# A change to a kernel

A Trainium2 kernel in raw Bass. Each change is traced through the code before it is run; then its result is given, and at the end why.

## The inputs

From the reference program:

~~~python
kernel_name = 'mk_seq_postln_d2_jaxref_r8_347a53'
~~~

The reference program's inputs, by name, type and shape:

~~~text
L0_attn_x: float32 [16, 256, 128]
L0_attn_ln1_g: float32 [128]
L0_attn_ln1_b: float32 [128]
L0_attn_w_qkv: float32 [128, 384]
L0_attn_b_qkv: float32 [384]
L0_attn_w_out: float32 [128, 128]
L0_attn_b_out: float32 [128]
L0_attn_ln2_g: float32 [128]
L0_attn_ln2_b: float32 [128]
L0_attn_w1: float32 [128, 512]
L0_attn_b1: float32 [512]
L0_attn_w2: float32 [512, 128]
L0_attn_b2: float32 [128]
L0_ffn_gate_weight: float32 [8, 128]
L0_ffn_w1: float32 [8, 512, 128]
L0_ffn_b1: float32 [8, 512]
L0_ffn_w2: float32 [8, 128, 512]
L0_ffn_b2: float32 [8, 128]
L1_attn_Wq: float32 [128, 128]
L1_attn_Wk: float32 [128, 128]
L1_attn_Wv: float32 [128, 128]
L1_attn_Wo: float32 [128, 128]
L1_attn_bo: float32 [128]
L1_ffn_gate_w: float32 [128, 8]
L1_ffn_w1: float32 [8, 128, 512]
L1_ffn_b1: float32 [8, 512]
L1_ffn_w2: float32 [8, 512, 128]
L1_ffn_b2: float32 [8, 128]
~~~

## The kernel

This version passes the check below. Parts that the changes do not touch are left out, as marked.

~~~python
import concourse.bass as bass
from concourse import mybir
from contextlib import ExitStack
P = 128
NB, TB, C = 16, 256, 128
T = NB * TB
NT = T // P
H, HD = 16, 8
BK = 64
E, F = 8, 512
FB = F // P
CT = 512
NC_ = T // CT
EPS = 1e-5
# ... lines 15 to 37 left out
class Tally:
    def __init__(self, eng, sem, per, b):
        self.eng, self.sem, self.per, self.b, self.n = eng, sem, per, b, 0
    def inc(self, ins):
        ins.then_inc(self.sem, 1)
        self.n += 1
    def wait(self):
        self.eng.wait_ge(self.sem, self.b * self.per + self.n)
    def link(self, ins):
        self.inc(ins)
        self.wait()
class Turn:
    def __init__(self, i, off):
        self.n, self.p, self.half = i * 2 + off, off % 2, i + off // 2
        self.first = isinstance(i, int) and i * 2 + off < 1
        self.early = isinstance(i, int) and i * 2 + off < 2
def wait(eng, sem, value):
    if isinstance(value, int) and value <= 0:
        return
    eng.wait_ge(sem, value)
def settle(eng, passed):
    eng.sem_inc(passed, 1)
# ... lines 60 to 67 left out
    def sb(self, name, shape, dt=F32):
        return self.ctx.enter_context(self.nc.sbuf_tensor(f"{self.tag}__{name}", shape, dt))
    def ps(self, name, shape, dt=F32):
        return self.ctx.enter_context(self.nc.psum_tensor(f"{self.tag}__{name}", shape, dt))
    def sem(self, name):
        self.sems.append(self.nc.alloc_semaphore(f"{self.tag}__{name}"))
        return self.sems[-1]
# ... lines 75 to 90 left out
def unpacked(m, name):
    dt, parts = PACKS[name]
    whole = m.sb(name, [P, sum(numbers(shape) for _, shape in parts)], dt)
    at, views = 0, {}
    for part, shape in parts:
        v = whole[:, at:at + numbers(shape)]
        at += numbers(shape)
        if len(shape) == 2:
            v = v.rearrange("p (a b) -> p a b", a=shape[0])
        if len(shape) == 3:
            v = v.rearrange("p (a b c) -> p a b c", a=shape[0], b=shape[1])
        views[part] = v
    return whole, views
# ... lines 104 to 122 left out
def attention_0(nc, d, keep, rows):
    with ExitStack() as ctx:
        m = Mem(nc, ctx, "a")
        (a32, f32), (a16, f16), (abf, bf16) = (unpacked(m, n) for n in ("a32", "a16", "abf"))
# ... lines 127 to 129 left out
        ident, ident16, identb, causal = keep["ident"], f16["ident16"], bf16["identb"], bf16["causal"]
        bo = m.sb("bo", [P, P])
# ... lines 132 to 136 left out
        mv = m.sb("mv", [P, 2, 2])
        half = m.sb("half", [P, 2])
        rstd = m.sb("rstd", [P, 2])
        hn = m.sb("hn", [P, 2, C])
# ... lines 141 to 143 left out
        low = m.sb("low", [P, 2, TB], F16)
# ... lines 145 to 155 left out
        S = m.ps("S", [P, 2, 512])
# ... lines 157 to 159 left out
        WA = m.ps("WA", [P, 512])
        WB = m.ps("WB", [P, 512])
        MT = MI[:, 0:256].bitcast(F16).rearrange("p (a b) -> p a b", a=4)
        loaded = m.sem("loaded")
        cleared = m.sem("cleared")
# ... lines 165 to 167 left out
        var_done = m.sem("var_done")
        rstd_done = m.sem("rstd_done")
        pool_ln = m.sem("pool_ln")
        passed_pool, passed_dve = m.sem("passed_pool"), m.sem("passed_dve")
        hn_done = m.sem("hn_done")
        lift_full, lift_free = m.sem("lift_full"), m.sem("lift_free")
        qk_full, low_done = m.sem("qk_full"), m.sem("low_done")
        proj_full, proj_free = m.sem("proj_full"), m.sem("proj_free")
        vproj_full, va_done = m.sem("vproj_full"), m.sem("va_done")
        out_full = m.sem("out_full")
        high_done = m.sem("high_done")
# ... lines 179 to 186 left out
        causal_done = m.sem("causal_done")
        pv_done = m.sem("pv_done")
        ot_free = m.sem("ot_free")
# ... lines 190 to 196 stand in the diff
        scale = float(HD) ** -0.5
        block = ctx.enter_context(nc.Block())
# ... lines 199 to 211 stand in the diff
                    sp.wait_ge(hn_done, i // 5 + 1)
                sp.dma_start(blanks[:, i], blank[:]).then_inc(blanked, 16)
# ... lines 214 to 220 stand in the diff
            pool.memset(mpad[:], 0.0).then_inc(cleared, 1)
            pool.wait_ge(cleared, 1)
            for v in va:
                pool.memset(v[:, :, :, HD:HD + 1], 1.0).then_inc(cleared, 1)
            pool.wait_ge(cleared, 4)
# ... lines 226 to 237 stand in the diff
                        ins = pool.tensor_tensor(keep["xs"][:, 2 * n + a, :], x[:, 2 * n + a, :], bo[:], ALU.add)
                    ins.then_inc(xb_done, 1)
                if what == "weights":
                    for u in (2 * k, 2 * k + 1):
                        pool.wait_ge(exp_done, n * 8 + u + 1)
                        settle(pool, passed_pool)
                        v = pt[:, u % 4, :].rearrange("p (a i) -> p a i", a=8)
                        pool.affine_select(out=v, in_=v, compare_op=ALU.is_ge, fill=0.0, base=BK,
                                           pattern=[[0, 8], [1, BK]],
                                           channel_multiplier=-1).then_inc(causal_done, 1)
# ... lines 248 to 256 stand in the diff
                        ins = act.activation(hT[:, BK:BK + TB], WA[:, 0:TB], ACT.Identity, scale=g1, bias=s1)
                    if n >= 4:
                        ins = act.activation(aT[:], WA[:, TB:2 * TB], ACT.Copy)
                    ins.then_inc(lift_free, 1)
                if what == "qk":
# ... lines 262 to 265 left out
                    ins.then_inc(high_done, 1)
                if what == "proj":
                    act.wait_ge(proj_full, n * 4 + k + 1)
# ... lines 269 to 277 left out
                if what == "weights":
                    for u in (2 * k, 2 * k + 1):
                        act.wait_ge(st_full, n * 8 + u + 1)
                        wait(act, pv_done, n * 8 + u - 3)
                        act.activation(pt[:, u % 4, :], ST[:, u % 2, :], ACT.Exp, scale=scale).then_inc(exp_done, 1)
                if what == "copy":
                    act.wait_ge(pv_done, n * 8 + 4 * k + 4)
                    wait(act, back_full, n * 2 - 1 + k)
                    act.activation(ots[:, k, :], OT[:], ACT.Copy).then_inc(ot_free, 1)
# ... lines 287 to 295 stand in the diff
                    t = Tally(dve, ln, 3, n)
                    for a in range(2):
                        t.inc(dve.bn_stats(st[:, a, :], x[:, 2 * n + a, :]))
                    t.wait()
                    settle(dve, passed_dve)
                    t.inc(dve.bn_aggr(mv[:, 0, :], st[:, 0, :]))
                    dve.bn_aggr(mv[:, 1, :], st[:, 1, :]).then_inc(var_done, 1)
                if what == "norm":
                    wait(dve, lift_full, n)
                    dve.wait_ge(rstd_done, n + 1)
                    dve.tensor_scalar(hn[:, 0, :], x[:, 2 * n, :], mv[:, 0, 0:1], rstd[:, 0:1],
                                      ALU.subtract, ALU.mult)
                    dve.tensor_scalar(hn[:, 1, :], x[:, 2 * n + 1, :], mv[:, 1, 0:1], rstd[:, 1:2],
                                      ALU.subtract, ALU.mult).then_inc(hn_done, 1)
                if what == "low":
                    dve.wait_ge(high_done, n + 1)
                    for a in range(2):
                        ins = dve.scalar_tensor_tensor(out=low[:, a, :], in0=WA[:, a * TB:(a + 1) * TB],
# ... lines 314 to 327 left out
                if what == "mpad":
                    dve.wait_ge(s_free, n * 8 + 4 * k + 4)
                    wait(dve, mt_full, n * 2 - 1 + k)
                    t = Tally(dve, mx_own, 2, n)
# ... lines 332 to 340 left out
                if what == "back":
                    o4 = MI[:].rearrange("p (g a e) -> p g a e", g=4, e=32)
                    dve.wait_ge(back_full, n * 2 + k + 1)
                    t = Tally(dve, norm_own, 2, n)
# ... lines 345 to 347 left out
                    ins = dve.tensor_tensor(ob[n % 2][:, k, :].rearrange("p (a g e) -> p g a e", a=4, g=4),
                                            o4[:, :, :, 0:HD], rc4[:, :, :, None].to_broadcast([P, 4, 4, HD]),
                                            ALU.mult)
                    ins.then_inc(back_free, 1)
                if what == "output":
                    dve.wait_ge(out_full, n + 1)
                    dve.wait_ge(xb_done, n + 1)
                    t = Tally(dve, x1_own, 1, n)
                    x1, xs = keep["x1"][:, 2 * n:2 * n + 2, :], keep["xs"][:, 2 * n:2 * n + 2, :]
                    t.inc(dve.tensor_tensor(x1, WB[:, 0:TB].rearrange("p (t c) -> p t c", t=2), xs, ALU.add))
                    t.wait()
                    dve.tensor_tensor(xs, x1, x[:, 2 * n:2 * n + 2, :], ALU.add).then_inc(x1_done, 1)
# ... lines 360 to 367 stand in the diff
            def step(what, n, k):
                if what == "lift":
                    wait(pe, lift_free, n)
                    wait(pe, proj_free, min(n * 4 - 1, NB * 4))
                    if n < NB:
                        pe.wait_ge(hn_done, n + 1)
                        for a in range(2):
                            ins = pe.transpose(WA[:, a * P:(a + 1) * P], hn[:, a, :], ident[:])
                    if n >= 4:
                        pe.wait_ge(back_free, n * 2 - 6)
                        for a in range(2):
                            ins = pe.transpose(WA[:, TB + a * P:TB + (a + 1) * P], ob[n % 2][:, a, :], ident[:])
                    ins.then_inc(lift_full, 1)
                if what == "qk":
                    pe.wait_ge(lift_free, n + 1)
                    pe.matmul(WA[:, 0:TB], wq[:], hT[:, BK:BK + TB], start=True, stop=True)
# ... lines 384 to 389 stand in the diff
                        wait(pe, x1_done, n - 3)
                    wait(pe, proj_free, n * 4 + k - 1 if k > 1 else 0)
                    for a in range(2):
                        dst, g, w = (WA, WB)[k % 2][:, a * TB:(a + 1) * TB], 2 * (k % 2) + a, k // 2
                        pe.matmul(dst, spread[:, 2 * w, g, :], high[:, w, :], start=True, stop=False)
                        ins = pe.matmul(dst, spread[:, 2 * w + 1, g, :], low[:, w, :], start=False, stop=True)
                    ins.then_inc(proj_full, 1)
# ... lines 397 to 449 left out
                if what == "back":
                    pe.wait_ge(ot_free, n * 2 + k + 1)
                    mi_taken(min(n * 2 + 3 + k, 2 * NB), n * 2 + k)
                    for a in range(4):
                        ins = pe.transpose(MI[:, a * P:(a + 1) * P], ots[:, k, a * P:(a + 1) * P], ident[:])
                    ins.then_inc(back_full, 1)
                if what == "output":
                    pe.wait_ge(lift_free, n + 5)
# ... lines 458 to 464 left out
M_JOBS = NC_
PAIRS_0 = NC_ * E
JOBS = M_JOBS + PAIRS_0
# ... lines 468 to 474 stand in the diff
    return ("m", s, 0) if s < M_JOBS else ("e", (s - M_JOBS) // E, (s - M_JOBS) % E)
def is_pair(s):
    return M_JOBS <= s < JOBS
# ... lines 478 to 491 left out
def places_0():
    order = [j for _, j in folds_0()]
    chunk = lambda j: job(j)[1]
    place = {j: k for k, j in enumerate(order)}
    opens = {j for k, j in enumerate(order) if all(chunk(i) != chunk(j) for i in order[:k])}
    closes = {j: s for k, (s, j) in enumerate(folds_0()) if all(chunk(i) != chunk(j) for i in order[k + 1:])}
    ended = {s + 1: chunk(j) for j, s in closes.items()}
    return place, opens, set(closes), ended
def uses_0(ended):
# ... lines 501 to 512 left out
            left.append(("sum", s - COUNT_0))
        if s == COUNT_0 + ROUNDS + 2:
            left.append(("gates", 0))
    return {u: k for k, u in enumerate(left)}, {u: k for k, u in enumerate(right)}
# ... lines 517 to 528 stand in the diff
        accm = m.sb("accm", [P, 2, CT])
        acc = m.sb("acc", [P, NC_, CT])
        tmp = m.sb("tmp", [P, CT])
        b2s = m.sb("b2s", [P, E])
        half = m.sb("half", [P, 4])
# ... lines 534 to 537 left out
        mv = m.sb("mv", [P, 4, 2])
        rstd = m.sb("rstd", [P, 4])
        r = m.sb("r", [P, 4, C])
# ... lines 541 to 547 stand in the diff
        Ls = m.sb("Ls", [P, N])
        below = m.sb("below", [P, 3, N])
        ones = m.sb("ones", [P, P])
# ... lines 551 to 558 left out
        add = m.sb("add", [P, 1], U32)
        kth = m.sb("kth", [P, 1])
        gt = m.sb("gt", [P, N])
        gT = m.sb("gT", [P, 2, P])
        HB = m.ps("HB", [P, 4, CT])
# ... lines 564 to 576 stand in the diff
        left, right = uses_0(ended)
        order = [j for _, j in folds_0()]
        xa, xs, x1, ident = keep["xa"], keep["xs"], keep["x1"], keep["ident"]
        def toks(c):
            return slice(c * CT, (c + 1) * CT)
        def tiles(c):
            return slice(4 * c, 4 * c + 4)
        def weights_of(s):
            kind, _, e = job(s)
# ... lines 586 to 596 stand in the diff
            eng.wait_ge(s_["qb_full"], right[use] + 1)
# ... lines 598 to 609 stand in the diff
            sp.wait_ge(s_["sent"], 16)
            for k, j in enumerate(order):
                _, c, e = job(j)
                wait(sp, s_["g_used"], k - G_RING + 1)
                sp.dma_start(G[:, k % G_RING], gates[e:e + 1, toks(c)].to_broadcast([P, CT])
                             ).then_inc(s_["g_in%d" % (k % G_RING)], 16)
        @block.gpsimd
        def _(pool):
            pool.memset(half[:], -0.5).then_inc(s_["half_set"], 1)
            pool.wait_ge(s_["half_set"], 1)
            done = 0
            for s in range(BEGIN, END):
                c = s + 2
                if 0 <= c < M_JOBS:
                    pool.wait_ge(s_["xh0_done"], c + 1)
                    pool.tensor_tensor(xl[:, toks(c)], h2[:], xh[:, toks(c)], ALU.subtract).then_inc(s_["xl0_done"], 1)
                if 0 <= s - 1 < M_JOBS or s in ended:
                    pool.wait_ge(s_["var_done"], done + 1)
                    settle(pool, s_["passed_pool"])
                    t = Tally(pool, s_["pool1"], 1, done)
                    t.link(pool.tensor_scalar(rstd[:], mv[:, :, 1], EPS, 1.0, ALU.add, ALU.mult))
                    pool.tensor_tensor(rstd[:], rstd[:], half[:], ALU.pow).then_inc(s_["rstd_done"], 1)
                    done += 1
                c = s + 4
                if 0 <= c < M_JOBS:
                    pool.wait_ge(s_["var0_done"], c + 1)
                    settle(pool, s_["passed_pool"])
                    t = Tally(pool, s_["pool0"], 1, c)
                    t.link(pool.tensor_scalar(rstd0[:], mv0[:, :, 1], EPS, 1.0, ALU.add, ALU.mult))
                    pool.tensor_tensor(rstd0[:], rstd0[:], half[:], ALU.pow).then_inc(s_["rstd0_done"], 1)
                c = s - 2
                if 0 <= c < M_JOBS:
                    pool.wait_ge(s_["xh1_done"], c + 1)
                    pool.tensor_tensor(xl[:, toks(c)], xT[:], xh[:, toks(c)], ALU.subtract).then_inc(s_["xl1_done"], 1)
        @block.scalar
        def _(act):
            act.wait_ge(s_["loaded"], 16)
            def hidden(j):
# ... lines 648 to 650 left out
                for f in range(FB):
                    act.wait_ge(s_["h_full"], 4 * j + f + 1)
                    wait(act, s_["lo%d_done" % (f // 2)], j - 1)
                    at = weights_of(j) * FB + f
# ... lines 655 to 661 left out
            def split(j):
                act.wait_ge(s_["wl%d" % (j % 2)], 32 * (j // 2 + 1))
# ... lines 664 to 666 left out
                ins.then_inc(s_["w_high"], 1)
            for s in range(BEGIN, END):
# ... lines 669 to 675 left out
                if 0 <= c < M_JOBS:
                    right_full(act, "lift", c)
                    wait(act, s_["xl0_done"], c)
# ... lines 679 to 681 left out
                    act.activation(xh[:, toks(c)], h2[:], ACT.Copy).then_inc(s_["xh0_done"], 1)
# ... lines 683 to 687 left out
                if 0 <= c < M_JOBS:
# ... lines 689 to 692 left out
                    act.activation(xT[:], QB[:], ACT.Copy).then_inc(s_["qb_free"], 1)
                    act.wait_ge(s_["qb_free"], right[("turn", c)] + 1)
                    act.activation(xh[:, toks(c)], xT[:], ACT.Copy).then_inc(s_["xh1_done"], 1)
# ... lines 696 to 698 left out
        def _(dve):
# ... lines 700 to 705 left out
            def low(j, i):
# ... lines 707 to 778 left out
            for s in range(BEGIN, END):
# ... lines 780 to 788 left out
                if 0 <= c < M_JOBS:
                    if c:
                        right_full(dve, "lift", c - 1)
                    dve.wait_ge(s_["rstd0_done"], c + 1)
                    for a in range(4):
                        ins = dve.tensor_scalar(hn[:, a, :], x1[:, 4 * c + a, :], mv0[:, a, 0:1], rstd0[:, a:a + 1],
                                                ALU.subtract, ALU.mult)
                        ins.then_inc(s_["hn_done"], 1) if a == 3 else first.inc(ins)
# ... lines 797 to 813 left out
                if post:
# ... lines 815 to 825 left out
                    for a in range(4):
                        ins = dve.bn_aggr(mv[:, a, :], st[:, a, :])
                        ins.then_inc(s_["var_done"], 1) if a == 3 else norms.inc(ins)
# ... lines 829 to 831 left out
                if 0 <= c < M_JOBS:
# ... lines 833 to 836 left out
                    for a in range(4):
                        ins = dve.bn_aggr(mv0[:, a, :], st0[:, a, :])
                        ins.then_inc(s_["var0_done"], 1) if a == 3 else first.inc(ins)
                if post:
                    c = post[1]
                    closed += 1
                    dve.wait_ge(s_["rstd_done"], closed)
# ... lines 844 to 847 left out
                if s == BEGIN + 1 or 0 <= s - 5 < E:
                    j = 0 if s == BEGIN + 1 else s - 4
                    e = (j + E) % (E + 1)
                    dve.wait_ge(s_["w_high"], j + 1)
# ... lines 852 to 855 left out
                    ins.then_inc(s_["w_done"], 1)
                    if j == 0:
                        dve.wait_ge(s_["loaded"], 16)
# ... lines 859 to 862 left out
        def _(pe):
# ... lines 864 to 867 left out
            def hidden(j):
                kind, c, e = job(j)
                pe.wait_ge(s_["xl0_done" if kind == "m" else "xl1_done"], c + 1)
                pe.wait_ge(s_["w_done"], 1 if kind == "m" else e + 2)
# ... lines 872 to 892 left out
            for s in range(BEGIN, END):
# ... lines 894 to 920 left out
                if 0 <= c < M_JOBS:
                    wait(pe, s_["qb_free"], right[("lift", c)])
                    pe.wait_ge(s_["hn_done"], c + 1)
# ... lines 924 to 959 left out
def blocks_1(nc, m, d, keep, rows, parts, out, banks, att):
    SS, BA, BB, BC, BD = banks
    c32, f32 = unpacked(m, "c32")
    estart, before, steps, number, lane = (f32[n] for n in ("estart", "before", "steps", "number", "lane"))
    xa, base, G, ident, ident16 = keep["xa"], keep["base"], keep["G"], keep["ident"], keep["ident16"]
# ... lines 965 to 989 left out
    which = m.sb("which", [P, 2, 2])
# ... lines 991 to 995 left out
    NG = NT // 4
# ... lines 997 to 999 left out
    mv = [m.sb(f"mv{q}", [P, 4, 2]) for q in range(NG)]
    rstd = [m.sb(f"rstd{q}", [P, 4]) for q in range(NG)]
    shift = [m.sb(f"shift{q}", [P, 4]) for q in range(NG)]
    half = m.sb("half", [P, 4])
    TP = [v[:, 0:BLOCK].bitcast(F16).rearrange("p (i t) -> p i t", i=2) for v in (BA, BB)]
    HB = SS[:].rearrange("p (k i) (f t) -> p k i f t", k=2, f=2)
    YB = [v[:, 0:2 * P].rearrange("p (a c) -> p a c", a=2) for v in (BC, BD)]
# ... lines 1007 to 1019 left out
    def fetch(eng, k):
        for p in range(RING):
            eng.wait_ge(s["scat%d" % p], 32 * ((NBLK - p + RING - 1) // RING))
        for q in range(NG):
            eng.dma_start(yb[q][:, k], both[:, k, 4 * q:4 * q + 4, :]).then_inc(s["got%d" % q], 16)
    loads = [(c32[:], d["c32"]), (b1[:], d["e1_b1"]), (b2[:], d["e1_b2"])]
    def early(sp):
        for dst, src in loads:
            sp.dma_start(dst, src).then_inc(s["loaded"], 16)
    def sync(sp):
        sp.wait_ge(s["table_done"], 1)
        for b in range(NBLK):
            wait(sp, s["tp_full"], b - XIN + 1)
            wait(sp, s["dest_done"], b - XIN + 1)
            at = sp.value_load(row_at[0:1, b:b + 1], min_val=0, max_val=NROWS - BLOCK)
            if b == 0:
                for p in range(SENT):
                    sp.wait_ge(att["sent%d" % p], NB // 2 // SENT * 128)
# ... lines 1038 to 1040 left out
        for q in range(NG):
            sp.wait_ge(s["xo_done"], q + 1)
            sp.dma_start(out[:, 4 * q:4 * q + 4, :], xo[q][:]).then_inc(s["stored"], 16)
        sp.wait_ge(s["stored"], 16 * NG)
    def normal(pool, q):
        pool.wait_ge(s["var_done"], q + 1)
# ... lines 1047 to 1049 left out
        pool.tensor_tensor(rstd[q][:], rstd[q][:], half[:], ALU.pow).then_inc(s["rstd_done"], 1)
    def gpsimd(pool):
        pool.memset(half[:], -0.5).then_inc(s["half_set"], 1)
        pool.wait_ge(s["half_set"], 1)
# ... lines 1054 to 1062 left out
    def scalar(act):
# ... lines 1064 to 1085 left out
        act.wait_ge(s["loaded"], 16 * len(loads))
# ... lines 1087 to 1105 left out
    def moved(dve, q):
        dve.wait_ge(s["rstd_done"], q + 1)
        dve.scalar_tensor_tensor(out=shift[q][:], in0=mv[q][:, :, 0], scalar=-1.0, in1=rstd[q][:],
                                 op0=ALU.mult, op1=ALU.mult).then_inc(s["shift_done"], 1)
    def vector(dve):
        settle(dve, s["dve_out"])
        dve.wait_ge(s["loaded"], 16 * len(loads))
# ... lines 1113 to 1128 left out
        c.link(dve.scalar_tensor_tensor(out=first[:], in0=eb[:], scalar=float(ROWS_OF), in1=inside[:],
                                        op0=ALU.mult, op1=ALU.add))
# ... lines 1131 to 1167 left out
        for q in range(NG):
# ... lines 1169 to 1174 left out
            for a in range(4):
                ins = dve.bn_aggr(mv[q][:, a, :], st[q % 2][:, a, :])
                ins.then_inc(s["var_done"], 1) if a == 3 else c.inc(ins)
# ... lines 1178 to 1180 left out
    def tensor(pe):
# ... lines 1182 to 1190 left out
        def hidden(b):
# ... lines 1192 to 1194 left out
            for f in range(FB):
                if f % 2 == 0:
                    wait(pe, s["gelu_done"], 2 * b - 3 + f // 2)
                dst, cut = HB[:, b % 2, f // 2, f % 2], ds(at[b] + f * P, P)
# ... lines 1199 to 1203 left out
        def down(b):
# ... lines 1205 to 1207 left out
            for a in range(2):
                dst, t = YB[p][:, a], slice(a * P, (a + 1) * P)
                for f in range(FB):
                    cut = ds(at[b] + f * P, P)
                    pe.matmul(dst, hh[p][:, f, t], w2h[:, cut], start=(f == 0), stop=False)
                    pe.matmul(dst, hh[p][:, f, t], w2l[:, cut], start=False, stop=False)
                    ins = pe.matmul(dst, hl[p][:, f, t], w2h[:, cut], start=False, stop=(f == FB - 1))
# ... lines 1215 to 1217 left out
        for h in range(2):
            ins = pe.transpose(GT[:, h], G[:, 16 * h:16 * h + 16].rearrange("p t e -> p (t e)"), ident[:])
# ... lines 1220 to 1232 left out
        pe.wait_ge(s["loaded"], 16 * len(loads))
        for q in range(NG):
# ... lines 1235 to 1242 left out
            pe.matmul(SUM[q][:], ident[:], xa[:, 4 * q:4 * q + 4, :].rearrange("p a c -> p (a c)"), start=False, stop=False)
        for q in range(NG):
            pe.wait_ge(s["got%d" % q], 32)
            for k in range(2):
                ins = pe.matmul(SUM[q][:], ident[:], yb[q][:, k].rearrange("p a c -> p (a c)"), start=False, stop=(k == 1))
            ins.then_inc(s["sum_full"], 1)
    return early, sync, gpsimd, scalar, vector, tensor
# ... lines 1250 to 1262 stand in the diff
        ks = [m.sb(f"ks{p}", [P, TB], F16) for p in range(3)]
        va = [m.sb(f"va{p}", [P, 2, LH, 32]) for p in range(3)]
        gv = m.sb("gv", [P, 2, GW + 1])
# ... lines 1266 to 1285 left out
        half = m.sb("half", [P, 2])
        r = m.sb("r", [P, 2, C])
        st = m.sb("st", [P, 2, 6])
        mv = m.sb("mv", [P, 2, 2])
        rstd = m.sb("rstd", [P, 2])
# ... lines 1291 to 1310 left out
        base, G = keep["base"], keep["G"]
        share = w1.shape[1] // NB
        stage = m.sb("stage", [P, 2, 2, share])
        split_to = ((w1, keep["w1h"], keep["w1l"]), (w2, keep["w2h"], keep["w2l"]))
        SS = m.ps("SS", [P, LH, 512])
        BA, BB, BC, BD = (m.ps(n, [P, 512]) for n in ("BA", "BB", "BC", "BD"))
# ... lines 1317 to 1323 stand in the diff
                 "r_own var_done pool_ln rstd_done xn_done high_rows rows_done lg_own lg_done ld_done le_done rank_own "
                 "eq_done rank_done chosen_done gk_done sc_own slot_done words_done scaled "
                 "passed_pool passed_dve landed0 landed1 split_high split_low")
        s = {n: m.sem(n) for n in names.split()}
        for p in range(SENT):
            s["sent%d" % p] = m.sem("sent%d" % p)
        def row_free(eng, q):
            wait(eng, s["sent%d" % (q % SENT)], q // SENT * 128)
# ... lines 1332 to 1350 stand in the diff
                    wait(sp, s["split_low"], n - 1)
                    for a, (src, _, _) in enumerate(split_to):
                        sp.dma_start(stage[:, n % 2, a],
                                     src[:, n * share:(n + 1) * share]).then_inc(s["landed%d" % (n % 2)], 16)
            parts_1(step)
            sync(sp)
        @block.gpsimd
        def _(pool):
            pool.memset(half[:], -0.5)
# ... lines 1360 to 1363 left out
            pool.memset(mpad[:], 0.0).then_inc(s["cleared"], 1)
            pool.wait_ge(s["cleared"], 1)
            for v in va:
                pool.memset(v[:, :, :, HD:HD + 1], 1.0).then_inc(s["cleared"], 1)
            pool.memset(gv[:, :, GW:GW + 1], 1.0).then_inc(s["cleared"], 1)
            for w in words:
                pool.memset(w[:, :, C + 5], 0.0)
            pool.memset(chosen[:, 4], 0.0).then_inc(s["cleared"], 1)
            ready(pool)
            def step(what, n):
                if what == "bias":
                    pool.wait_ge(s["lift_full"], n + 1)
                    for a in range(2):
                        ins = pool.tensor_tensor(xa[:, 2 * n + a, :], xa[:, 2 * n + a, :], bo[:], ALU.add)
                    ins.then_inc(s["xb_done"], 1)
                if what == "split":
                    pool.wait_ge(s["split_high"], n + 1)
                    for a, (_, w_high, w_low) in enumerate(split_to):
                        cut = slice(n * share, (n + 1) * share)
                        ins = pool.tensor_tensor(w_low[:, cut], stage[:, n % 2, a], w_high[:, cut], ALU.subtract)
# ... lines 1384 to 1400 left out
                if what == "join" and n < NB + 4:
                    n = n - 4
                    pool.wait_ge(s["var_done"], n + 1)
# ... lines 1404 to 1406 left out
                    pool.tensor_tensor(rstd[:], rstd[:], half[:], ALU.pow).then_inc(s["rstd_done"], 1)
# ... lines 1408 to 1417 left out
        def _(act):
            ready(act)
            def step(what, n):
                if what == "lift":
                    act.wait_ge(s["lift_full"], n + 1)
                    act.activation(xT[:], BA[:, 0:TB], ACT.Copy).then_inc(s["lift_free"], 1)
                if what == "project":
                    act.wait_ge(s["proj_full"], n + 1)
                    wait(act, s["low_done"], n)
                    act.activation(high[:, 0], BA[:, 0:TB], ACT.Copy)
                    act.activation(high[:, 1], BA[:, TB:2 * TB], ACT.Identity,
                                   bias=cols[:, 0:1]).then_inc(s["high_done"], 1)
# ... lines 1430 to 1432 left out
                if what == "weights":
                    act.wait_ge(s["st_full"], n + 1)
                    wait(act, s["pv_full"], n)
                    act.activation(pt[:], SS[:, :, 0:3 * P], ACT.Exp, scale=scale).then_inc(s["exp_done"], 1)
                if what == "features":
                    wait(act, s["kf_done"], n)
                    wait(act, s["pv_full"], n - 2)
                    for a, bank in enumerate((BC, BD)):
# ... lines 1441 to 1445 left out
                        act.activation(ke[:, a], kn[:, a], ACT.Exp).then_inc(s["ke_done"], 1)
                    wait(act, s["qt_full"], n)
                    act.activation(qe[:], qd[:], ACT.Exp).then_inc(s["qe_done"], 1)
                if what == "lower":
                    act.wait_ge(s["lower_full"], n - 3)
# ... lines 1451 to 1454 left out
                    ins.then_inc(s["lower_free"], 1)
# ... lines 1456 to 1468 left out
                if what == "split":
                    act.wait_ge(s["landed%d" % (n % 2)], 32 * (n // 2 + 1))
                    act.activation(stage[:, n % 2], stage[:, n % 2], ACT.Copy, scale=WS).then_inc(s["scaled"], 1)
# ... lines 1472 to 1475 left out
                if what == "rank":
                    act.wait_ge(s["ld_done"], n + 1)
                    act.activation(le[:], ld[:], ACT.Exp).then_inc(s["le_done"], 1)
# ... lines 1479 to 1481 left out
        def _(dve):
            ready(dve)
            def step(what, n):
                if what == "low":
                    dve.wait_ge(s["high_done"], n + 1)
# ... lines 1487 to 1542 left out
                if what == "linear":
                    dve.wait_ge(s["lin_full"], n + 1)
                    wait(dve, s["lower_full"], n)
# ... lines 1546 to 1556 left out
                if what == "join":
                    dve.wait_ge(s["join_full"], n - 3)
# ... lines 1559 to 1570 left out
                    ins.then_inc(s["join_free"], 1)
                    dve.wait_ge(s["join_free"], n - 3)
                    if n < NB + 4:
# ... lines 1574 to 1579 left out
                        dve.bn_aggr(mv[:, 1, :], st[:, 1, :]).then_inc(s["var_done"], 1)
                if what == "norm":
                    dve.wait_ge(s["rstd_done"], n + 1)
# ... lines 1583 to 1632 left out
        def _(pe):
            ready(pe)
            def step(what, n):
                if what == "lift":
                    wait(pe, s["low_done"], min(n, NB))
                    wait(pe, s["lower_free"], min(n - 3, NB + 1))
                    wait(pe, s["lift_free"], n)
                    for a in range(2):
                        ins = pe.transpose(BA[:, a * P:(a + 1) * P], xa[:, 2 * n + a, :], ident[:])
                    ins.then_inc(s["lift_full"], 1)
                if what == "project":
                    pe.wait_ge(s["lift_free"], n + 1)
                    pe.matmul(BA[:, 0:TB], wql[:], xT[:], start=True, stop=True)
                    pe.matmul(BA[:, TB:2 * TB], wkl[:], xT[:], start=True, stop=True).then_inc(s["proj_full"], 1)
# ... lines 1647 to 1718 left out
                if what == "back":
                    wait(pe, s["q2_done"], min(n + 2, NB))
                    wait(pe, s["join_free"], n)
                    pe.wait_ge(s["ots_done"], n + 1)
                    for k in range(2):
                        ins = pe.transpose(BB[:, k * P:(k + 1) * P], ots[:, k * P:(k + 1) * P], ident[:])
                    ins.then_inc(s["back_full"], 1)
                if what == "lower":
                    wait(pe, s["low_done"], min(n, NB))
                    wait(pe, s["lower_free"], n - 4)
                    if n < NB + 4:
                        pe.wait_ge(s["ob_done"], n - 3)
                        pe.wait_ge(s["lin_done"], n - 3)
                        for a in range(2):
                            ins = pe.transpose(BA[:, a * P:(a + 1) * P], ob[:, a, :], ident[:])
                    if n >= 5:
                        pe.wait_ge(s["xn_done"], n - 4)
                        for a in range(2):
                            ins = pe.transpose(BA[:, TB + a * P:TB + (a + 1) * P], xa[:, 2 * (n - 5) + a, :], ident[:])
                    ins.then_inc(s["lower_full"], 1)
                if what == "join":
                    wait(pe, s["q2_done"], min(n - 1, NB))
                    wait(pe, s["ob_done"], min(n - 3, NB))
                    wait(pe, s["join_free"], n - 4)
                    pe.wait_ge(s["lower_free"], min(n - 3, NB + 1))
# ... lines 1744 to 1747 left out
                    if n >= 7 and n % 2:
# ... lines 1749 to 1752 left out
                        for a in range(4):
                            ins = pe.matmul(BB[:, at + (a + 1) * E:at + 5 * E].rearrange("p (a e) -> p a e", e=E), ones[:],
                                            chosen[:, a:a + 1].to_broadcast([P, 4 - a, E]), start=False,
# ... lines 1756 to 1760 left out
                    ins.then_inc(s["join_full"], 1)
            parts_1(step)
            tensor(pe)
def program(nc, d, out):
    gates0 = nc.dram_tensor("gates0", [E, T], F32, kind="Internal").ap()
    rows = nc.dram_tensor("rows", [NROWS, ROW], F32, kind="Internal").ap()
    parts = nc.dram_tensor("parts", [2 * T, C], F32, kind="Internal").ap()
    with ExitStack() as ctx:
# ... lines 1769 to 1776 stand in the diff
        with ExitStack() as c2:
# ... lines 1778 to 1784 stand in the diff
    lead = w.shape[:-1]
    out = np.zeros(lead + (rows, 4, 32), w.dtype)
    v = w.reshape(lead + (rows, 4, HD))
# ... lines 1788 to 1790 left out
def constants():
# ... lines 1792 to 1794 left out
    c["ident"] = np.eye(P, dtype=np.float32)
# ... lines 1796 to 1816 left out
    c["tok"] = (np.arange(NT)[None, :] * P + np.arange(P)[:, None]).astype(np.float32)
# ... lines 1818 to 1827 left out
    low = np.zeros((P, 2), np.float32)
    for g in range(4):
        low[32 * g + 16:32 * g + 24, 0] = -1.0
        low[32 * g + 8:32 * g + 16, 1] = -1.0
# ... lines 1832 to 1906 left out
~~~

## The check

Each version is built for the chip and then run in the instruction-level simulator with its race detector on. The run must end, and the outputs must be finite and agree with the reference within bounds. A version can fail by a data race, a semaphore race, a deadlock, NaN or inf, wrong values, a read of memory that it has not written, or a refusal by the build. The simulator fills memory that was never written with NaN and refuses most reads of bytes that still belong to an earlier tile. The race detector takes semaphore waits and drains, with what follows from them, as order. Queue order serves between TensorE's matmuls and transposes, except in the row-tile case below; on another engine it does not order a compute instruction's write after an earlier compute instruction's read, whatever the distance. It also counts as data races, when nothing orders them, two engines on one PSUM bank and 32-partition quadrant, reads included; two matmuls from different row tiles of one tiling mode into one bank and quadrant; and two Pool instructions in which different Q7 cores both read or both write the same 16 partitions, the cores being counted from each operand's start partition. A wait on an engine's compute instruction covers its earlier compute instructions. Most reads of SBUF or PSUM bytes last written under another tensor's name are refused, padding included.

## Change 1, to the kernel above

~~~diff
--- before.py
+++ after.py
@@ -190,7 +190,9 @@
         norm_own = m.sem("norm_own")
         x1_own = m.sem("x1_own")
         x1_done = m.sem("x1_done")
-        LOADS = 10
+        LOADS = 8
+        first_in, half_set, warm = m.sem("first_in"), m.sem("half_set"), m.sem("warm")
+        scrap = m.sb("scrap", [P, 2])
         def rows_landed(eng, n):
             eng.wait_ge(x_first if n < 2 else x_rest, 16)
         g1, s1 = cols[:, 0:1], cols[:, 1:2]
@@ -199,13 +201,16 @@
         @block.sync
         def _(sp):
             sp.dma_start(x[:, 0:4, :], d["x"][:, 0:4, :]).then_inc(x_first, 16)
-            for dst, src in ((a32[:], d["a32"]), (ident[:], d["ident"]), (a16[:], d["a16"]), (abf[:], d["abf"]),
+            for dst, src in ((ident[:], d["ident"]), (a32[:], d["a32"])):
+                sp.dma_start(dst, src).then_inc(first_in, 16)
+            for dst, src in ((a16[:], d["a16"]), (abf[:], d["abf"]),
                              (bo[:], d["b_out"].to_broadcast([P, C])), (bv[:], d["b_v"]),
                              (ks[0][:, :, 0:BK], d["kpad"]), (ks[1][:, :, 0:BK], d["kpad"]),
                              (ks[2][:, :, 0:BK], d["kpad"]),
                              (keep["gate0"][:], d["gate0"])):
                 sp.dma_start(dst, src).then_inc(loaded, 16)
             sp.dma_start(x[:, 4:NT, :], d["x"][:, 4:NT, :]).then_inc(x_rest, 16)
+            keep["fetch_dense"](sp)
             sp.wait_ge(blank_set, 1)
             for i in range(BLANKS * NC_):
                 if i % 5 == 0:
@@ -214,7 +219,15 @@
             sp.wait_ge(blanked, 16 * BLANKS * NC_)
         @block.gpsimd
         def _(pool):
-            pool.memset(half[:], -0.5)
+            def power(n):
+                pool.wait_ge(var_done, n + 1)
+                settle(pool, passed_pool)
+                t = Tally(pool, pool_ln, 1, n)
+                t.link(pool.tensor_scalar(rstd[:], mv[:, :, 1], EPS, 1.0, ALU.add, ALU.mult))
+                pool.tensor_tensor(rstd[:], rstd[:], half[:], ALU.pow).then_inc(rstd_done, 1)
+            pool.memset(half[:], -0.5).then_inc(half_set, 1)
+            pool.wait_ge(half_set, 1)
+            power(0)
             for v in va:
                 pool.memset(v[:], 0.0)
             pool.memset(hT[:, 0:BK], 0.0)
@@ -226,12 +239,8 @@
             pool.memset(blank[:], BLANK).then_inc(blank_set, 1)
             pool.wait_ge(loaded, 16 * LOADS)
             def step(what, n, k):
-                if what == "stats":
-                    pool.wait_ge(var_done, n + 1)
-                    settle(pool, passed_pool)
-                    t = Tally(pool, pool_ln, 1, n)
-                    t.link(pool.tensor_scalar(rstd[:], mv[:, :, 1], EPS, 1.0, ALU.add, ALU.mult))
-                    pool.tensor_tensor(rstd[:], rstd[:], half[:], ALU.pow).then_inc(rstd_done, 1)
+                if what == "stats" and n:
+                    power(n)
                 if what == "norm":
                     rows_landed(pool, n)
                     for a in range(2):
@@ -248,9 +257,13 @@
             parts_0(step)
         @block.scalar
         def _(act):
-            act.wait_ge(loaded, 16 * LOADS)
-            act.wait_ge(cleared, 4)
+            act.wait_ge(half_set, 1)
+            act.activation(scrap[:], half[:], ACT.Exp).then_inc(warm, 1)
+            act.wait_ge(first_in, 32)
             def step(what, n, k):
+                if what == "proj" and n == 0 and k == 0:
+                    act.wait_ge(loaded, 16 * LOADS)
+                    act.wait_ge(cleared, 4)
                 if what == "lift":
                     act.wait_ge(lift_full, n + 1)
                     if n < NB:
@@ -287,9 +300,11 @@
             parts_0(step)
         @block.vector
         def _(dve):
-            dve.wait_ge(loaded, 16 * LOADS)
-            dve.wait_ge(cleared, 4)
             def step(what, n, k):
+                if what == "low" and n == 0:
+                    dve.wait_ge(first_in, 32)
+                    dve.wait_ge(loaded, 16 * LOADS)
+                    dve.wait_ge(cleared, 4)
                 if what == "stats":
                     rows_landed(dve, n)
                     wait(dve, rstd_done, n)
@@ -360,8 +375,7 @@
             parts_0(step)
         @block.tensor
         def _(pe):
-            pe.wait_ge(loaded, 16 * LOADS)
-            pe.wait_ge(cleared, 4)
+            pe.wait_ge(first_in, 32)
             def mi_taken(shifts, backs):
                 wait(pe, mt_free, shifts)
                 wait(pe, back_free, backs)
@@ -384,6 +398,9 @@
                     pe.matmul(WA[:, TB:2 * TB], wk[:], hT[:, BK:BK + TB], start=True,
                               stop=True).then_inc(qk_full, 1)
                 if what == "proj":
+                    if n == 0 and k == 0:
+                        pe.wait_ge(loaded, 16 * LOADS)
+                        pe.wait_ge(cleared, 4)
                     pe.wait_ge(low_done, n + 1)
                     if k == 1:
                         wait(pe, va_done, n)
@@ -468,7 +485,6 @@
 COUNT_0 = M_JOBS + 2
 ROUNDS = 15
 FOLD_0 = COUNT_0 + ROUNDS + 6
-SPARE = 6
 G_RING = 8
 BEGIN, END = -4, JOBS + 3
 def job(s):
@@ -517,12 +533,11 @@
 def dense_0(nc, d, keep, gates, rows):
     with ExitStack() as ctx:
         m = Mem(nc, ctx, "d")
-        d32, f32 = unpacked(m, "d32")
+        f32, stage = keep["d32"], keep["stage"]
         b1, cols, b2, bitf = f32["b1"], f32["cols"], f32["b2"], f32["bitf"]
         bits = f32["bits"].bitcast(U32)
         xh, xl = m.sb("xh", [P, T], F16), m.sb("xl", [P, T], F16)
         w1h, w1l, w2h, w2l = (m.sb(n, [P, (E + 1) * FB * P], F16) for n in ("w1h", "w1l", "w2h", "w2l"))
-        stage = m.sb("stage", [P, 2, 2, FB * P])
         hf = m.sb("hf", [P, 2, FB, CT])
         hh = m.sb("hh", [P, 2, FB, CT], F16)
         hl = m.sb("hl", [P, 2, FB, CT], F16)
@@ -541,7 +556,6 @@
         hn = m.sb("hn", [P, 4, C])
         h2 = m.sb("h2", [P, CT])
         xT = m.sb("xT", [P, CT])
-        spare = m.sb("spare", [P, SPARE, CT])
         G = m.sb("G", [P, G_RING, CT])
         N = NT * E
         L = keep["logits"][:].rearrange("p a e -> p (a e)")
@@ -564,13 +578,12 @@
         YB = m.ps("YB", [P, 2, CT])
         PB = m.ps("PB", [P, CT])
         QB = m.ps("QB", [P, CT])
-        names = ("loaded half_set w_high w_done var0_done rstd0_done hn_done lift_done xl0_done "
+        names = ("half_set w_high w_done var0_done rstd0_done hn_done lift_done xl0_done "
                  "ln0 ln1 pool0 pool1 passed_pool passed_dve h_full h_free hi_done lo0_done lo1_done y_full yf0 yf1 macc_done "
                  "pb_full pb_free qb_full qb_free xh0_done xT_done xh1_done xl1_done var_done rstd_done xn_done "
                  "own counted raw_done gt_done sent g_used acc_done fold_own b2_done")
         s_ = {n: m.sem(n) for n in names.split()}
-        for p in range(2):
-            s_["wl%d" % p] = m.sem("wl%d" % p)
+        s_["loaded"], s_["wl0"], s_["wl1"] = keep["d32_in"], keep["wl0"], keep["wl1"]
         for p in range(G_RING):
             s_["g_in%d" % p] = m.sem("g_in%d" % p)
         place, opens, closes, ended = places_0()
@@ -586,11 +599,12 @@
             return E if kind == "m" else e
         def raw(s):
             i = s - M_JOBS
-            if i < SPARE:
-                return spare[:, i]
-            i -= SPARE
-            v = (x1 if i < NC_ else xs)[:, tiles(i % NC_), :]
-            return v.rearrange("p a c -> p (a c)")
+            if i < 2 * NC_:
+                v = (x1 if i < NC_ else xs)[:, tiles(i % NC_), :]
+                return v.rearrange("p a c -> p (a c)")
+            i -= 2 * NC_
+            return (hn[:].rearrange("p a c -> p (a c)"), h2[:], stage[:, 0, 0], stage[:, 0, 1],
+                    stage[:, 1, 0], stage[:, 1, 1])[i]
         def left_full(eng, *use):
             eng.wait_ge(s_["pb_full"], left[use] + 1)
         def right_full(eng, *use):
@@ -598,12 +612,12 @@
         block = ctx.enter_context(nc.Block())
         @block.sync
         def _(sp):
-            sp.dma_start(d32[:], d["d32"]).then_inc(s_["loaded"], 16)
-            for j in range(E + 1):
-                wait(sp, s_["w_done"], j - 1)
+            for j in range(2, E + 1):
+                sp.wait_ge(s_["w_done"], j - 1)
                 for a, n in enumerate(("w1", "w2")):
-                    src = d["m_" + n] if j == 0 else d["e0_" + n][:, (j - 1) * CT:j * CT]
-                    sp.dma_start(stage[:, j % 2, a], src).then_inc(s_["wl%d" % (j % 2)], 16)
+                    sp.dma_start(stage[:, j % 2, a], d["e0_" + n][:, (j - 1) * CT:j * CT]
+                                 ).then_inc(s_["wl%d" % (j % 2)], 16)
+            keep["fetch_att"](sp)
             sp.wait_ge(s_["gt_done"], 1)
             cells = gates.rearrange("e (t j) -> (e t) j", j=P).rearrange("(a p) j -> p a j", p=P)
             sp.dma_start(cells, gT[:]).then_inc(s_["sent"], 16)
@@ -1250,13 +1264,12 @@
 def attention_1(nc, d, keep, rows, parts, out, w1, w2):
     with ExitStack() as ctx:
         m = Mem(nc, ctx, "b")
-        (b32, f32), (b16, f16), (bbf, bf16) = (unpacked(m, n) for n in ("b32", "b16", "bbf"))
+        f32, f16, bf16, bo = (keep[n] for n in ("b32", "b16", "bbf", "bo"))
         wql, wkl, wg, wo = f32["wql"], f32["wkl"], f32["wg"], f32["wo"]
         cols = f32["cols"]
         same_head, before, gate1 = f32["same_head"][0:GW], f32["before"], f32["gate1"]
         ident16, identb, causal, causalT = f16["ident16"], bf16["identb"], bf16["causal"], bf16["causalT"]
         ident, xa = keep["ident"], keep["xa"]
-        bo = m.sb("bo", [P, P])
         xT = m.sb("xT", [P, TB])
         high = m.sb("high", [P, 2, TB], F16)
         qs = [m.sb(f"qs{p}", [P, TB], F16) for p in range(2)]
@@ -1317,7 +1330,7 @@
         OT, LN = SS[:, 0, 0:2 * P], SS[:, 1, 0:2 * GW]
         MT = BB[:, 0:P].bitcast(F16).rearrange("p (k q) -> p k q", k=2)
         CX = BC[0:GW, 0:3 * (GW + 1)].rearrange("p (u e) -> p u e", u=3)
-        names = ("loaded cleared lift_full lift_free lower_full lower_free join_full join_free proj_full high_done "
+        names = ("cleared lift_full lift_free lower_full lower_free join_full join_free proj_full high_done "
                  "low_done s_full mx_own max_done mpad_done back_full norm_own ob_done ctx_full ctx_own "
                  "ctx_done qt_full qt_done mt_full q2_done st_full exp_done wide_full "
                  "qd_done ke_done keys_done kf_done qe_done q_own qr_done pv_full ots_done lin_full lin_done xb_done "
@@ -1332,19 +1345,15 @@
         keep["ident16"] = ident16
         early, sync, gpsimd, scalar, vector, tensor = blocks_1(nc, Mem(nc, ctx, "c"), d, keep, rows, parts, out,
                                                                (SS, BA, BB, BC, BD), s)
-        loads = [(b32[:], d["b32"]), (b16[:], d["b16"]), (bbf[:], d["bbf"]), (bo[:], d["b_bo"].to_broadcast([P, C])),
-                 (base[:], d["first_row"])]
         scale = float(HD) ** -0.5
         heads = lambda v: v.rearrange("p a (h e) -> p a h e", e=HD)
         toks = lambda n: slice(n * TB, (n + 1) * TB)
         def ready(eng):
-            eng.wait_ge(s["loaded"], 16 * len(loads))
+            eng.wait_ge(keep["att_in"], 16 * 5)
             eng.wait_ge(s["cleared"], 6)
         block = ctx.enter_context(nc.Block())
         @block.sync
         def _(sp):
-            for dst, src in loads:
-                sp.dma_start(dst, src).then_inc(s["loaded"], 16)
             early(sp)
             def step(what, n):
                 if what == "fetch":
@@ -1769,8 +1778,26 @@
         m = Mem(nc, ctx, "keep")
         keep = {"ident": m.sb("ident", [P, P]), "gate0": m.sb("gate0", [P, E]),
                 "xa": m.sb("xa", [P, NT, C]), "logits": m.sb("logits", [P, NT, E])}
+        tiles = {}
+        for n in ("b32", "b16", "bbf"):
+            tiles[n], keep[n] = unpacked(m, n)
+        keep["bo"], keep["base"], keep["att_in"] = m.sb("bo", [P, P]), m.sb("base", [P, E]), m.sem("att_in")
+        def fetch_att(sp):
+            for dst, src in ((tiles["b32"][:], d["b32"]), (tiles["b16"][:], d["b16"]), (tiles["bbf"][:], d["bbf"]),
+                             (keep["bo"][:], d["b_bo"].to_broadcast([P, C])), (keep["base"][:], d["first_row"])):
+                sp.dma_start(dst, src).then_inc(keep["att_in"], 16)
+        keep["fetch_att"] = fetch_att
         with ExitStack() as c1:
             m1 = Mem(nc, c1, "dense")
+            d32, keep["d32"] = unpacked(m1, "d32")
+            keep["stage"] = m1.sb("stage", [P, 2, 2, FB * P])
+            keep["d32_in"], keep["wl0"], keep["wl1"] = m1.sem("d32_in"), m1.sem("wl0"), m1.sem("wl1")
+            def fetch_dense(sp):
+                sp.dma_start(d32[:], d["d32"]).then_inc(keep["d32_in"], 16)
+                for j, (w1, w2) in enumerate(((d["m_w1"], d["m_w2"]), (d["e0_w1"][:, 0:CT], d["e0_w2"][:, 0:CT]))):
+                    for a, src in enumerate((w1, w2)):
+                        sp.dma_start(keep["stage"][:, j, a], src).then_inc(keep["wl%d" % j], 16)
+            keep["fetch_dense"] = fetch_dense
             keep["x1"], keep["xs"] = m1.sb("x1", [P, NT, C]), m1.sb("xs", [P, NT, C])
             attention_0(nc, d, keep, rows)
             dense_0(nc, d, keep, gates0, rows)
@@ -1778,7 +1805,7 @@
             m2 = Mem(nc, c2, "routed")
             for n in ("w1h", "w1l", "w2h", "w2l"):
                 keep[n] = m2.sb(n, [P, E * FB * P], F16)
-            keep["base"], keep["G"] = m2.sb("base", [P, E]), m2.sb("G", [P, NT, E])
+            keep["G"] = m2.sb("G", [P, NT, E])
             attention_1(nc, d, keep, rows, parts, out, d["e1_w1"], d["e1_w2"])
 def heads_to_rows(w, rows, copies=(0, 1, 2)):
     import numpy as np
~~~

### Trace

**Step 1. The hunks in order.**
- attention_0 names: `LOADS` 10 to 8; new semaphores `first_in`, `half_set`, `warm`; new tile `scrap` [P, 2].
- attention_0 sync: `ident` and `a32` count on `first_in`; `fetch_dense` is issued after the x rows.
- attention_0 Pool: `power(n)`; `power(0)` moves ahead of the memsets.
- attention_0 Act, DVE, PE: the opening waits on `loaded` and `cleared` move to the first "proj" or "low".
- dense_0: `SPARE` and `spare` go; `raw` uses x1, xs, hn, h2 and stage; `d32`, `stage`, `loaded`, `wl0`, `wl1` come from `keep`; sync begins at j = 2 and calls `fetch_att`.
- attention_1: b32, b16, bbf, bo and base come from `keep`; `ready` waits on `att_in`.
- program: allocates these and defines the two fetch functions.

**Step 2. DMA counts.** `first_in` gets ident and a32: 2 × 16 = 32, and the waits ask for 32. The `loaded` list is a16, abf, bo, bv, three kpad copies and gate0: 8, so 128 = 16 × 8. `att_in` gets five DMAs, and `ready` asks for 16 * 5 = 80. Every wait asks for the full total of what has been issued, so no partial completion can satisfy it.

**Step 3. Pool start.** `pool.memset(half[:], -0.5).then_inc(half_set, 1)` is followed by a wait, so `pow` reads finished bytes. `power(0)` waits for var_done 1. Can DVE reach that? Stats 0 needs only x_first, because `wait(dve, rstd_done, 0)` returns at once. x_first covers x[:, 0:4], tiles 0 to 3, enough for n = 0 and 1. The Tally asks pool_ln >= 0*1+1, met by its own `link`. Pool then does the memsets and reaches `cleared` 4. DVE norm 0 needs rstd_done 1, which `power(0)` gives. PE lift 0 needs hn_done 1 and first_in. Nothing before those waits on `cleared`, so there is no cycle. Step "stats" with n = 0 is skipped and n = 1 runs `power(1)`, so rstd_done still counts one per n.

**Step 4. Act start.** The warm-up reads `half` after half_set and writes `scrap`, which nothing else names. Concurrent reads of `half` by Pool do not conflict. `warm` has no waiter, hence no ambiguous wait. Exp on an SBUF tile of fp32 is a legal activation.

**Step 5. Lift 0 without `cleared`.** Act writes `hT[:, BK:BK + TB]`, columns 64 to 319; Pool's `memset(hT[:, 0:BK], 0.0)` may run at the same time on columns 0 to 63. The bytes are disjoint. The scale and bias are g1 and s1 from `cols`, whose definition is left out; a32 is the fp32 pack, and first_in covers it if `cols` lies there. PE's transpose reads `hn` and `ident`, the latter under first_in. The qk matmuls read wq, wk and hT from column 64, after lift_free; wq's definition is left out too, and a32 is the likely pack. Act's qk body is not printed in full.

**Step 6. Who needs the other loads first?** `spread` and `low` are used in PE "proj", after the moved `loaded` and `cleared` waits. Could the v projection, which may read hT below column 64, come before proj 0? In proj, `if k == 1: wait(pe, va_done, n)` asks at n only for the previous v results, so v projection n follows proj n, 1. DVE's stats and norm touch only x, st, mv, rstd and hn; "low" 0 then waits for first_in, loaded and cleared. Act's proj writes ks after loaded, so the kpad DMA into other columns is finished. The moved waits therefore precede each printed need.

**Step 7. Prefetch into dense.** `fetch_dense` writes d32 and both stage slots, allocated in m1 before attention_0, so no attention_0 tile shares them. The tensors keep their names in dense_0. wl0 and wl1 each receive 32; `split(j)` waits for 32 * (j // 2 + 1): j = 0 and 1 need 32. The sync loop at j = 2 waits w_done 1, meaning slot 0 is consumed; the last, j = 8, waits 7. These are the same values as before. `e0_w1[:, 0:CT]` equals the old slice at j = 1. The 16 on d32_in serves `loaded` 16.

**Step 8. Raw slots, first eight.** i = 0 (s = 8) writes x1 chunk 0, sooner than the old i = 6. Readers of x1 are the first norm's DVE statistics and `hn` instruction. Pool's matching offset is s + 4, so chunk 7's statistics fall near s = 3, and its norm a few steps on at most, while raw i = 7 comes at s = 15. A later DVE write needs more than queue order after an earlier DVE read: hn_done goes to PE, and PE's later matmuls lead to the output whose completion precedes the raw write. xs chunk 0 is taken at i = 8, s = 16; the m jobs' posts run for `0 <= s - 1 < M_JOBS`, ending at s = 8, and rstd_done brings that order back to DVE.

**Step 9. Raw slots 16 to 21.** These run at s = 24 to 29. hn is [P, 4, C] viewed as 512 columns; h2 is [P, CT]; each stage slice is FB*P = 512, so shapes agree. Is stage free? Weight steps end at s = 12 (`0 <= s - 5 < E`, j = 8). PE's hidden waits w_done e + 2, 9 at e = 7, s = 15; by s = 24 every output follows all nine weight splits and so every stage read and DMA. h2 is read by Act and by Pool; PE waits xl0_done for all chunks and Pool waited on xh0_done, so both reads are covered. hn is last read by PE transposes, ahead of later PE work. Old capacity was 6 + 16 = 22 and new is 16 + 6 = 22, so the index reaches at most 5 unless the old code reused a slot; the fold order is left out.

**Step 10. attention_1's packs.** `fetch_att` writes keep tiles that nothing else uses before `ready`; each engine printed calls `ready` first. Base is waited on through the same count, as before. `names` drops "loaded" from `s`, and `loads` in attention_1 is no longer referenced in the printed lines; blocks_1 has its own. Tags keep names distinct: `keep__bo` against `a__bo`, `dense__stage` against `b__stage`.

**Step 11. Space.** dense_0 loses spare, 6 × 512 × 4 = 12 KiB, and gains the b packs and bo, mostly 128-column matrices. attention_0 gains 8 KiB of stage plus packs, and dense_0's big arrays are not live there. attention_1 keeps the same total. The totals cannot be formed.

**Step 12. Weighing.** No race, cycle or unwritten read appears in the printed lines. The riskiest new access is the raw write into stage and hn; `pe.wait_ge(s_["w_done"], 1 if kind == "m" else e + 2)` closes the stage part. Left-out users of a16 data before proj 0, or raw index 22, would be the remaining ways to fail. The forecast is a pass.

Verdict before the run: it passes the check (chance of passing: 83 in 100).

### Result

The version passed the check. It also gave the right result on a Trainium2 chip.

## Why change 1 passed

A near version failed with a data race:

~~~text
RaceCondition: Single-core race (core 0)
WRITE(d__xT) without proper synchronization with prior op READ(d__xT) which is Pool instruction #256, but this WRITE is only synchronized with Pool instructions through #255.
Prior Instruction I-7751 :  PL TensorTensor wait:S[d__xh1_done]>=8 out=[dt.float16@d__xl_set+3584:[[4096, 128], [1, 512]]] in=[dt.float32@d__xT_set:[[512, 128], [1, 512]], dt.float16@d__xh_set+3584:[[4096, 128], [1, 512]]] op=AluOpType.subtract  update:S[d__xl1_done]++1
[cut]
~~~

From that version to this one:

~~~diff
--- before.py
+++ after.py
@@ -604,5 +604,5 @@
                 return v.rearrange("p a c -> p (a c)")
             i -= 2 * NC_
-            return (hn[:].rearrange("p a c -> p (a c)"), h2[:], xT[:], stage[:, 0, 0], stage[:, 0, 1],
+            return (hn[:].rearrange("p a c -> p (a c)"), h2[:], stage[:, 0, 0], stage[:, 0, 1],
                     stage[:, 1, 0], stage[:, 1, 1])[i]
         def left_full(eng, *use):
~~~

The easiest place to break is the new `raw` pool: after x1 and xs it reuses tiles, some of them last read on other engines. The near version put `xT[:]` third, so i = 18, s = 26.

Its message names Pool's read in `pool.tensor_tensor(xl[:, toks(c)], xT[:], xh[:, toks(c)], ALU.subtract)`, waiting xh1_done >= 8, so c = 7, as instruction #256. The write knows Pool only through #255. The writing engine is not named; it is likely DVE storing a raw result.

The code shows why. Pair jobs run chunk by chunk, so `pe.wait_ge(s_["xl0_done" if kind == "m" else "xl1_done"], c + 1)` asks only xl1_done 3 for s = 26; it asks 8 first at s = 64.

`h2[:]` is different. Its Pool read counts on xl0_done, and the eight "m" jobs make PE ask for xl0_done 8 at job 7, far before i = 17, s = 25.

stage is closed by w_done: nine splits end at s = 12, and PE asks for 9 at s = 15. The tuple without `xT[:]` keeps the pool at 22 slots, the old count of 6 + 16.

The deciding rule, from the check's text and the message: a compute instruction's write needs a wait or a drain, with what follows from them, that covers an earlier instruction's read of the same bytes.

The trace in hindsight. The forecast was right. No step that the forecast rests on proved false. Step 10's "each engine printed calls `ready` first" is inexact: Pool runs its memsets before `ready(pool)`, and the printed sync lines never call it; neither touches a prefetched tile there. Step 9 decided it: "PE waits xl0_done for all chunks" is exactly the order that h2 has and xT lacks. It did not contrast this with xl1_done, of which PE asks only 3 at s = 26.

The recounts hold: 22 slots, s = 24 to 29 for the last six, w_done 9 at s = 15, 8 KiB of stage.

Steps 5 and 6 rested on left-out lines for `cols`, wq and the v projection; "v projection n follows proj n, 1" was a guess from `wait(pe, va_done, n)`. The pass settles these doubts, the space sum and raw index 22 for this run.

To carry over. When scratch results move into a retired tile, find its last reader on every engine and the semaphore that reader raises, then compute which value the writer's chain has waited for at that step; a tile used by chunk-ordered jobs may be released much later than its last read.
